# A change to a kernel

A Trainium2 kernel in Tile for eight cores. Each change is traced through the code before it is run; then its result is given, and at the end why.

## The inputs

From the reference program:

~~~python
kernel_name = 'mk_decoder_postln_d1_seqx_r4_b8bfa3'
~~~

The reference program's inputs, by name, type and shape, before any split over the cores:

~~~text
x: bfloat16 [4, 512, 256]
ctx_1024: bfloat16 [4, 512, 256]
L0_attn_w_q: bfloat16 [256, 256]
L0_attn_w_k: bfloat16 [256, 256]
L0_attn_w_v: bfloat16 [256, 256]
L0_attn_w_o: bfloat16 [256, 256]
L0_xattn_w_sim: bfloat16 [768]
L0_xattn_b_sim: bfloat16 [1]
L0_xattn_W_qv: bfloat16 [1024, 256]
L0_xattn_b_qv: bfloat16 [256]
L0_ffn_router_w: bfloat16 [160, 256]
L0_ffn_expert_bias: bfloat16 [160]
L0_ffn_w_gate: bfloat16 [160, 128, 256]
L0_ffn_w_down: bfloat16 [160, 256, 128]
L0_ffn_w_gate_shared: bfloat16 [128, 256]
L0_ffn_w_down_shared: bfloat16 [256, 128]
~~~

## The kernel

This version passes the check below. Parts that the changes do not touch are left out, as marked.

~~~python
from contextlib import ExitStack
from concourse import bass, mybir
F32 = mybir.dt.float32
BF = mybir.dt.bfloat16
I32 = mybir.dt.int32
AF = mybir.ActivationFunctionType
OP = mybir.AluOpType
AX = mybir.AxisListType
P = 128
NE = 160
NCH = 20
EARLY = 9
KH = 32
CAP = 32
def input_shard_spec():
    return {
        "x": (("core_a", "core_b"), None, None),
        "ctx_1024": (("core_a", "core_b"), None, None),
    }
def kernel(tc, ins, outs):
    nc = tc.nc
    out = outs[0]
# ... lines 23 to 26 left out
    with (
        tc.tile_pool(name="const", bufs=1) as const,
        tc.tile_pool(name="wpool", bufs=1) as wpool,
        tc.tile_pool(name="work", bufs=2) as work,
        tc.tile_pool(name="dram", bufs=1, space=bass.MemoryType.DRAM) as dram,
        tc.tile_pool(name="mid", bufs=2) as mid,
        ExitStack() as ps_moe,
        ExitStack() as ps_front,
    ):
        psS = ps_front.enter_context(tc.tile_pool(name="psS", bufs=3, space=bass.MemoryType.PSUM))
        psA = ps_front.enter_context(tc.tile_pool(name="psA", bufs=2, space=bass.MemoryType.PSUM))
        def big():
            return psS.tile([P, 1024], F32, name="big")
        def acc():
            return psA.tile([P, 512], F32, name="acc")
        CH = 4096
        W = wpool.tile([P, NCH * CH], BF, name="W")
        class Arena:
            def __init__(self, lo, hi):
                self.off, self.hi = lo * CH, hi * CH
            def tile(self, shape, dt, parts=P):
                n = 1
                for d in shape:
                    n *= d
                ne = n * (2 if dt == F32 else 1)
                ne += ne % 2
                assert self.off + ne <= self.hi, (self.off, ne, self.hi)
                v = W[0:parts, self.off:self.off + ne]
                self.off += ne
                if dt == F32:
                    v = v.bitcast(F32)
                v = v[:, 0:n]
                if len(shape) == 2:
                    v = v.rearrange("p (a b) -> p a b", a=shape[0])
                elif len(shape) == 3:
                    v = v.rearrange("p (a b c) -> p a b c", a=shape[0], b=shape[1])
                elif len(shape) == 4:
                    v = v.rearrange("p (a b c d) -> p a b c d", a=shape[0], b=shape[1], c=shape[2])
                return v
        arA = Arena(EARLY, 14)
        arX = Arena(14, 18)
        arR = Arena(18, 20)
        x_nat = arA.tile([4, 256], BF)
# ... lines 70 to 72 left out
        def load_nat(q, name):
            t = arA.tile([2, 256], BF)
            q.dma_start(out=t[:], in_=ins[name][:, :].rearrange("(t p) d -> p t d", p=P))
            return t
# ... lines 77 to 79 left out
        def load_wT(name, rows, kk=2, ar=None):
            t = ar.tile([kk, rows], BF) if ar else const.tile([P, kk, rows], BF, name=name + "T")
            nc.sync.dma_start_transpose(out=t[:], in_=ins[name][:, :])
            return t
        woT = load_wT("L0_attn_w_o", 256, ar=arX)
        cT = arX.tile([2, 512], BF)
# ... lines 86 to 89 left out
        c_nat = arX.tile([4, 256], BF)
        nc.scalar.dma_start(out=c_nat[:], in_=ctx[0, :, :].rearrange("(t p) d -> p t d", p=P))
        wqv = arX.tile([8, 256], BF)
        nc.scalar.dma_start(out=wqv[:], in_=ins["L0_xattn_W_qv"][:, :].rearrange("(t p) d -> p t d", p=P))
        ident = arR.tile([P], F32)
# ... lines 95 to 99 left out
        identb = const.tile([P, P], BF, name="identb")
        nc.vector.tensor_copy(identb[:], ident[:])
        wkP = arA.tile([2, 16, 32], BF)
        wqP = arA.tile([2, 16, 32], BF)
        nc.vector.memset(wkP[:], 0.0)
        nc.vector.memset(wqP[:], 0.0)
        vA = arA.tile([4, 16, 17], BF)
        nc.gpsimd.memset(vA[:], 1.0)
        mps = [arA.tile([2, 4, 32], BF) for _ in range(2)]
        for m in mps:
            nc.gpsimd.memset(m[:], 0.0)
        ones_f = arR.tile([P], F32, 1)
        nc.gpsimd.memset(ones_f[:], 1.0)
        ones_b = arR.tile([P], BF, 1)
        nc.gpsimd.memset(ones_b[:], 1.0)
        nhalf = const.tile([P, 2], F32, name="nhalf")
        nc.gpsimd.memset(nhalf[:, 0:2], -0.5)
        x1b = arX.tile([2, 257], BF)
        nc.gpsimd.memset(x1b[:], 1.0)
        onesP = const.tile([P, P], BF, name="onesP")
        nc.gpsimd.memset(onesP[:], 1.0)
        upper = const.tile([P, P], BF, name="upper")
# ... lines 122 to 126 left out
        zrow = const.tile([1, P], BF, name="zrow")
        nc.gpsimd.memset(zrow[:], 0.0)
        hot = const.tile([P, 2], BF, name="hot")
        nc.gpsimd.memset(hot[:], 0.0)
        kiota = const.tile([P, KH], F32, name="kiota")
        nc.gpsimd.iota(kiota[:], pattern=[[1, KH]], base=0, channel_multiplier=0, allow_small_or_imprecise_dtypes=True)
        eid = work.tile([P, 2], I32, name="eid", bufs=1)
        nc.gpsimd.iota(eid[:], pattern=[[P, 2]], base=0, channel_multiplier=1)
        elo = work.tile([P, 2], I32, name="elo", bufs=1)
        nc.vector.tensor_scalar(elo[:], eid[:], 7, None, op0=OP.bitwise_and)
        eidf = work.tile([P, 2], F32, name="eidf", bufs=1)
        nc.vector.tensor_copy(eidf[:], eid[:])
        elof = work.tile([P, 2], F32, name="elof", bufs=1)
        nc.vector.tensor_copy(elof[:], elo[:])
        eoff = const.tile([P, 2, 2], F32, name="eoff")
# ... lines 142 to 145 left out
        row16 = const.tile([P, 1], F32, name="row16")
# ... lines 147 to 150 left out
        wsim_r = const.tile([6, P], BF, name="wsim_r")
        nc.gpsimd.dma_start(out=wsim_r[:], in_=ins["L0_xattn_w_sim"][:].rearrange("(t p) -> t p", p=P))
        bqv = arR.tile([2, 256], BF, 1)
        for r in range(2):
            nc.gpsimd.dma_start(out=bqv[:, r, :], in_=ins["L0_xattn_b_qv"][:].rearrange("(o d) -> o d", o=1))
        ebias = arR.tile([NE], BF, 1)
        nc.gpsimd.dma_start(out=ebias[:], in_=ins["L0_ffn_expert_bias"][:].rearrange("(o d) -> o d", o=1))
        bsim = const.tile([P, 1], BF, name="bsim")
        nc.gpsimd.dma_start(out=bsim[:], in_=ins["L0_xattn_b_sim"][:].rearrange("(o d) -> o d", o=1).to_broadcast([P, 1]))
        wg_all, wd_all = ins["L0_ffn_w_gate"], ins["L0_ffn_w_down"]
        def load_chunk(ch):
            e0 = ch * 8
            c0 = ch * CH
            gT = W[:, c0:c0 + 2048].rearrange("p (k n) -> p k n", k=2)
            dT = W[:, c0 + 2048:c0 + CH].rearrange("p (o n) -> p o n", o=1)
            t1 = nc.sync.dma_start_transpose(out=gT, in_=wg_all[e0:e0 + 8, :, :].rearrange("e i h -> (e i) h"))
            t2 = nc.sync.dma_start_transpose(out=dT, in_=wd_all[e0:e0 + 8, :, :].rearrange("e h i -> (e h) i"))
            return t1, t2
        for ch in range(EARLY):
            load_chunk(ch)
        xT = arA.tile([2, 512], BF)
        def tr_bank(srcs):
            pt = acc()
            ptb = pt[:].bitcast(BF)
            for i, b in enumerate(srcs):
                nc.tensor.transpose(ptb[:, i * P:(i + 1) * P], b, identb[:])
            return ptb
# ... lines 178 to 182 left out
        ptb = tr_bank([wk_n[:, t, kk * P:(kk + 1) * P] for kk in range(2) for t in range(2)])
# ... lines 184 to 186 left out
        ptb = tr_bank([wq_n[:, t, kk * P:(kk + 1) * P] for kk in range(2) for t in range(2)])
# ... lines 188 to 190 left out
        xTo = arA.tile([2, 256], BF)
        nc.vector.tensor_copy(xTo[:], xT[:, :, bass.ds(half * 256, 256)])
        wvT = arA.tile([2, 256], BF)
        ptb = tr_bank([wv_n[:, t, kk * P:(kk + 1) * P] for kk in range(2) for t in range(2)])
        nc.scalar.copy(wvT[:].rearrange("p a b -> p (a b)"), ptb[:, 0:512])
        kT = arA.tile([4, 512], BF)
        qT = arA.tile([4, 256], BF)
        def project(g2):
            pk = big()
            pq = acc()
            for gi in range(2):
                g = g2 * 2 + gi
                for kk in range(2):
                    nc.tensor.matmul(
                        pk[:, gi * 512:(gi + 1) * 512],
                        lhsT=wkP[:, kk, 4 * g:4 * g + 4, :].rearrange("p h e -> p (h e)"),
                        rhs=xT[:, kk, :], start=(kk == 0), stop=(kk == 1),
                    )
                nc.scalar.activation(
                    kT[:, g, :], pk[:, gi * 512:(gi + 1) * 512], AF.Identity, bias=row16[:],
                )
                for kk in range(2):
                    nc.tensor.matmul(
                        pq[:, gi * 256:(gi + 1) * 256],
                        lhsT=wqP[:, kk, 4 * g:4 * g + 4, :].rearrange("p h e -> p (h e)"),
                        rhs=xTo[:, kk, :], start=(kk == 0), stop=(kk == 1),
                    )
                nc.vector.tensor_copy(qT[:, g, :], pq[:, gi * 256:(gi + 1) * 256])
        project(0)
        x_own = arA.tile([2, 256], BF)
        nc.gpsimd.tensor_copy(x_own[:], x_nat[:, bass.ds(half * 2, 2), :])
        qTm = arA.tile([4, 256], BF)
        po = []
        mxs = {}
        def max_step(g, qt, hp2):
            if g not in mxs:
                mxs[g] = work.tile([P, 2, 4], F32, name="mx")
            s = big()
            for hh in range(2):
                j = 2 * hp2 + hh
                nc.tensor.matmul(
                    s[:, hh * 512:(hh + 1) * 512],
                    lhsT=qT[32 * j:32 * j + 32, g, qt * P:(qt + 1) * P],
                    rhs=kT[32 * j:32 * j + 32, g, :], start=True, stop=True,
                    tile_position=(32 * j, 0),
                )
            nc.vector.tensor_reduce(
                out=mxs[g][:, qt, 2 * hp2:2 * hp2 + 2], in_=s[:].rearrange("p (a b) -> p a b", a=2),
                axis=AX.X, op=OP.max, negate=True,
            )
        def max_done(g):
            mp = mps[g % 2]
            nc.vector.tensor_copy(mp[:, :, :, 16], mxs[g][:])
            for qt in range(2):
                nc.tensor.matmul(
                    po[qt][:, 272:400], lhsT=mp[:, qt, :, :].rearrange("p a b -> p (a b)"),
                    rhs=identb[:], start=True, stop=True,
                )
                nc.vector.tensor_tensor(
                    out=qTm[:, g, qt * P:(qt + 1) * P], in0=po[qt][:, 272:400], in1=qT[:, g, qt * P:(qt + 1) * P], op=OP.add,
                )
        pTs = {}
        pTb = [arA.tile([2, 2, 2, 256], BF) for _ in range(3)]
        def soft_scores(g, hp2, kp):
            if kp == 0:
                pTs[g, hp2] = pTb[(2 * g + hp2) % 3]
            pT = pTs[g, hp2]
            s = big()
            for ki in range(2):
                for hh in range(2):
                    j = 2 * hp2 + hh
                    kt = 2 * kp + ki
                    nc.tensor.matmul(
                        s[:, hh * 512 + ki * 256:hh * 512 + (ki + 1) * 256],
                        lhsT=kT[32 * j:32 * j + 32, g, kt * P:(kt + 1) * P],
                        rhs=qTm[32 * j:32 * j + 32, g, :], start=True, stop=True,
                        tile_position=(32 * j, 0),
                    )
            nc.scalar.activation(pT[:, kp].rearrange("p a b c -> p (a b c)"), s[:], AF.Exp)
        def soft_av(g, hp2):
            pT = pTs[g, hp2]
            for hh in range(2):
                h = 4 * g + 2 * hp2 + hh
                for qt in range(2):
                    for kt in range(4):
                        nc.tensor.matmul(
                            po[qt][:, h * 17:(h + 1) * 17],
                            lhsT=pT[:, kt // 2, hh, kt % 2, qt * P:(qt + 1) * P],
                            rhs=vA[:, kt, h, :], start=(kt == 0), stop=(kt == 3),
                        )
        def mstep(n):
            max_step(n // 4, (n % 4) // 2, n % 2)
        def sstep(n):
            soft_scores(n // 4, (n % 4) // 2, n % 2)
            if n % 2 == 1 and n > 1:
                soft_av((n - 2) // 4, ((n - 2) % 4) // 2)
        mstep(0)
        mstep(1)
        project(1)
        pv = big()
        for kt in range(4):
            for kk in range(2):
                nc.tensor.matmul(
                    pv[:, kt * 256:(kt + 1) * 256], lhsT=xT[:, kk, kt * P:(kt + 1) * P],
                    rhs=wvT[:, kk, :], start=(kk == 0), stop=(kk == 1),
                )
        nc.scalar.copy(
            vA[:, :, :, 0:16], pv[:].rearrange("p (t h e) -> p t h e", t=4, e=16),
        )
        mstep(2)
        mstep(3)
        po.extend(acc() for _ in range(2))
        mstep(4)
        max_done(0)
        mstep(5)
        for g in range(4):
            for n in range(4):
                sstep(4 * g + n)
                m = 4 * g + 6 + n
                if n == 3 and g < 3:
                    max_done(g + 1)
                if m < 16:
                    mstep(m)
        soft_av(3, 1)
        oc = arA.tile([2, 256], BF)
        for qt in range(2):
            rs = work.tile([P, 16], F32, name="rs")
            pov = po[qt][:, 0:272].rearrange("p (h e) -> p h e", e=17)
            nc.vector.reciprocal(rs[:], pov[:, :, 16])
            nc.vector.tensor_tensor(
                out=oc[:, qt, :].rearrange("p (h e) -> p h e", e=16), in0=pov[:, :, 0:16],
                in1=rs[:].unsqueeze(2).to_broadcast([P, 16, 16]), op=OP.mult,
            )
        def transpose_rows(src, dst):
            ptb = tr_bank([src[:, qt, kk * P:(kk + 1) * P] for kk in range(2) for qt in range(2)])
            nc.vector.tensor_copy(dst[:].rearrange("p a b -> p (a b)"), ptb[:, 0:512])
        def ln_stats(h):
            mv = work.tile([P, 2, 2], F32, name="mv")
            rstd = work.tile([P, 2], F32, name="rstd")
            for it in range(2):
                st = work.tile([P, 6], F32, name="st")
                nc.vector.bn_stats(out=st[:], in_=h[it])
                nc.vector.bn_aggr(out=mv[:, it, :], in_=st[:])
            nc.gpsimd.tensor_scalar(rstd[:], mv[:, :, 1], 1e-5, None, op0=OP.add)
            nc.gpsimd.tensor_tensor(out=rstd[:], in0=rstd[:], in1=nhalf[:, 0:2], op=OP.pow)
            return mv, rstd
        def ln_out(eng, o, h, mv, rstd, it):
            eng.tensor_scalar(o, h, mv[:, it, 0:1], rstd[:, it:it + 1], op0=OP.subtract, op1=OP.mult)
        ocT = arA.tile([2, 256], BF)
        transpose_rows(oc, ocT)
        hbuf = arX.tile([2, 256], F32)
        x1 = arX.tile([2, 256], F32)
        pw = acc()
        h1 = hbuf
        for qt in range(2):
            for kk in range(2):
                nc.tensor.matmul(
                    pw[:, qt * 256:(qt + 1) * 256], lhsT=ocT[:, kk, qt * P:(qt + 1) * P], rhs=woT[:, kk, :],
                    start=(kk == 0), stop=(kk == 1),
                )
            nc.vector.tensor_tensor(out=h1[:, qt, :], in0=pw[:, qt * 256:(qt + 1) * 256], in1=x_own[:, qt, :], op=OP.add)
        mv, rstd = ln_stats([h1[:, 0, :], h1[:, 1, :]])
        for qt in range(2):
            ln_out(nc.vector, x1b[:, qt, 0:256], h1[:, qt, :], mv, rstd, qt)
        for qt in range(2):
            ln_out(nc.gpsimd, x1[:, qt, :], h1[:, qt, :], mv, rstd, qt)
        wsim = const.tile([P, 6], F32, name="wsim")
        ps = acc()
        psb = ps[:].bitcast(BF)
        nc.tensor.transpose(psb[:, 0:6], wsim_r[:], identb[0:6, 0:6])
        nc.vector.tensor_copy(wsim[:], psb[:, 0:6])
        wsimb = const.tile([P, 6], BF, name="wsimb")
        nc.vector.tensor_copy(wsimb[:], wsim[:])
        bsimf = const.tile([P, 1], F32, name="bsimf")
        nc.vector.tensor_copy(bsimf[:], bsim[:])
        x1T = arX.tile([2, 256], BF)
        transpose_rows(x1b, x1T)
        z = arX.tile([2, 256], BF)
        for kk in range(2):
            nc.vector.tensor_scalar(
                z[:, kk, :], x1T[:, kk, :], wsim[:, 4 + kk:5 + kk], wsim[:, 2 + kk:3 + kk], op0=OP.mult, op1=OP.add,
            )
        pa = acc()
        AT = arX.tile([4, 256], BF)
        mrow = const.tile([P, 2], F32, name="mrow")
        psim = big()
        for it in range(2):
            for kk in range(2):
                nc.tensor.matmul(
                    psim[:, it * 512:(it + 1) * 512], lhsT=z[:, kk, it * P:(it + 1) * P], rhs=cT[:, kk, :],
                    start=(kk == 0), stop=(kk == 1),
                )
        for it in range(2):
            for kk in range(2):
                nc.tensor.matmul(
                    pa[:, it:it + 1], lhsT=x1T[:, kk, it * P:(it + 1) * P], rhs=wsimb[:, kk:kk + 1],
                    start=(kk == 0), stop=(kk == 1),
                )
        nmr = work.tile([P, 2], F32, name="nmr")
        nc.vector.tensor_reduce(
            out=nmr[:], in_=psim[:].rearrange("p (a b) -> p a b", a=2), axis=AX.X, op=OP.max, negate=True,
        )
        nc.vector.scalar_tensor_tensor(
            out=mrow[:], in0=pa[:, 0:2], scalar=bsimf[:], in1=nmr[:], op0=OP.add, op1=OP.subtract,
        )
        mm = work.tile([P, 1], F32, name="mm")
        nc.vector.tensor_tensor(out=mm[:], in0=mrow[:, 0:1], in1=mrow[:, 1:2], op=OP.max)
        pt = acc()
        nc.tensor.transpose(pt[0:1, 0:P], mm[:], ident[:])
        mine = arR.tile([264], F32, 1)
        nc.gpsimd.memset(mine[:], 0.0)
        nc.vector.tensor_reduce(out=mine[:, 257:258], in_=pt[0:1, 0:P], axis=AX.X, op=OP.max)
        nc.tensor.matmul(pt[:, 256:257], lhsT=ones_f[:], rhs=mine[:, 257:258], start=True, stop=True)
        nloc = work.tile([P, 1], F32, name="nloc")
        nc.vector.tensor_scalar(nloc[:], pt[:, 256:257], -1.0, None, op0=OP.mult)
        u = work.tile([P, 2], BF, name="u")
        nc.scalar.activation(u[:], mrow[:], AF.Exp, bias=nloc[:])
        pv2 = acc()
        for it in range(2):
            nc.tensor.matmul(
                pv2[0:1, 0:257], lhsT=u[:, it:it + 1], rhs=x1b[:, it, :], start=(it == 0), stop=(it == 1),
            )
        nc.vector.tensor_copy(mine[:, 0:257], pv2[0:1, 0:257])
        every = arX.tile([8, 264], F32, 1)
# ... lines 415 to 418 left out
        for it in range(2):
            A = arX.tile([512], BF)
            rsum = work.tile([P, 1], F32, name="rsum")
            nc.scalar.activation(A[:], psim[:, it * 512:(it + 1) * 512], AF.Exp, bias=nmr[:, it:it + 1], accum_out=rsum[:])
            rinv = work.tile([P, 1], F32, name="rinv")
# ... lines 424 to 427 left out
        hqT = arX.tile([2, 256], BF)
        xhT = arX.tile([2, 256], BF)
        xcT = arX.tile([2, 256], BF)
# ... lines 431 to 439 left out
        x2 = const.tile([P, 2, 256], F32, name="x2")
        feats = [x1T, hqT, xhT, xcT]
        pf = acc()
        def feat(it, f):
            for kk in range(2):
                nc.tensor.matmul(
                    pf[:, it * 256:(it + 1) * 256], lhsT=feats[f][:, kk, it * P:(it + 1) * P], rhs=wqv[:, 2 * f + kk, :],
                    start=False, stop=(f == 3 and kk == 1 and it == 1),
                )
        nc.tensor.matmul(pf[:], lhsT=ones_b[:], rhs=bqv[:].rearrange("o r d -> o (r d)"), start=True, stop=False)
        for it in range(2):
            for f in range(3):
                feat(it, f)
        pr = arR.tile([2, 264], F32, 1)
        nc.vector.tensor_copy(pr[:], every[:, bass.ds((pid // 2) * 2, 2), :])
        gm = work.tile([1, 1], F32, name="gm")
        nc.vector.tensor_tensor(out=gm[:], in0=pr[:, 0, 257:258], in1=pr[:, 1, 257:258], op=OP.max)
        wgt = work.tile([1, 2], F32, name="wgt")
        nc.vector.tensor_scalar(wgt[:], pr[:, :, 257], gm[:], None, op0=OP.subtract)
        nc.scalar.activation(wgt[:], wgt[:], AF.Exp)
        warm = work.tile([1, 2], F32, name="warm")
        nc.scalar.activation(warm[:, 0:1], wgt[:, 0:1], AF.Sigmoid)
        sw = work.tile([1, 2], F32, name="sw")
        tot = work.tile([1, 1], F32, name="tot")
# ... lines 464 to 468 left out
        for kk in range(2):
# ... lines 470 to 474 left out
        hc = work.tile([P, 2], F32, name="hc")
# ... lines 476 to 479 left out
        for it in range(2):
# ... lines 481 to 484 left out
        mv, rstd = ln_stats([h2[:, 0, :], h2[:, 1, :]])
        for it in range(2):
            ln_out(nc.vector, x2[:, it, :], h2[:, it, :], mv, rstd, it)
        x2b = const.tile([P, 2, 256], BF, name="x2b")
        nc.gpsimd.tensor_copy(x2b[:], x2[:])
        rwT_f = arR.tile([2, NE], F32)
        nc.gpsimd.tensor_copy(rwT_f[:], rwT[:])
        ebf = arR.tile([NE], F32, 1)
        nc.gpsimd.tensor_copy(ebf[:], ebias[:])
        x2Tf = arR.tile([2, 256], F32)
        x2T = const.tile([P, 2, 256], BF, name="x2T")
        pt = acc()
        for it in range(2):
# ... lines 498 to 500 left out
        for it in range(2):
            nc.vector.tensor_copy(x2Tf[:, :, it * P:(it + 1) * P], ptv[:, it])
        for it in range(2):
            nc.scalar.copy(x2T[:, :, it * P:(it + 1) * P], ptv[:, it])
        pl = acc()
        lg = arR.tile([2, NE], F32)
        for it in range(2):
            nc.tensor.matmul(pl[:, it * NE:(it + 1) * NE], lhsT=ones_f[:], rhs=ebf[:], start=True, stop=False)
            for kk in range(2):
                nc.tensor.matmul(
                    pl[:, it * NE:(it + 1) * NE], lhsT=x2Tf[:, kk, it * P:(it + 1) * P], rhs=rwT_f[:, kk, :],
                    start=False, stop=(kk == 1),
                )
            nc.vector.tensor_copy(lg[:, it, :], pl[:, it * NE:(it + 1) * NE])
        eneg = arR.tile([2, NE], F32)
        nc.scalar.activation(eneg[:].rearrange("p a b -> p (a b)"), pl[:, 0:2 * NE], AF.Sigmoid)
        nc.scalar.activation(warm[:, 1:2], eneg[0:1, 0, 0:1], AF.Silu)
        rep = arR.tile([2, NE], F32)
        for it in range(2):
            t8 = work.tile([P, 8], F32, name="t8")
            nc.vector.max(out=t8[:], in_=lg[:, it, :])
            nc.vector.match_replace(out=rep[:, it, :], in_to_replace=t8[:], in_values=lg[:, it, :], imm_value=-3.0e38)
        maskb = const.tile([P, 2, NE], BF, name="maskb")
        nc.vector.tensor_tensor(out=maskb[:], in0=rep[:], in1=lg[:], op=OP.not_equal)
        pn = acc()
        for it in range(2):
# ... lines 527 to 530 left out
        maskc = const.tile([P, 2, NE], BF, name="maskc")
# ... lines 532 to 541 left out
        for hf in range(2):
            OH = const.tile([P, CAP, 2, NE // 2], BF, name=f"OH{hf}")
            OHs.append(OH)
        def build(hf, s0=0, s1=CAP):
            for sl in range(s0, s1):
                nc.vector.tensor_scalar(
                    OHs[hf][:, sl], posm[:, :, hf * 80:(hf + 1) * 80], float(sl + 1), None, op0=OP.is_equal,
                )
        build(0)
        sg2 = arR.tile([2, NE], F32)
        nc.vector.tensor_tensor(out=sg2[:], in0=maskb[:], in1=eneg[:], op=OP.mult)
        ssum = work.tile([P, 2], F32, name="ssum")
# ... lines 554 to 556 left out
        cb = const.tile([P, 2, NE], BF, name="cb")
        for it in range(2):
            nc.vector.tensor_scalar(cb[:, it, :], sg2[:, it, :], ssum[:, it:it + 1], 2.5, op0=OP.mult, op1=OP.mult)
        hl = {}
        def hot_count():
            p = bank()
            for it in range(2):
                nc.tensor.matmul(p[:, 0:1], lhsT=maskb[:, it, 0:P], rhs=onesP[:, 0:1], start=(it == 0), stop=(it == 1))
            for it in range(2):
                nc.tensor.matmul(p[0:32, 1:2], lhsT=maskb[:, it, P:NE], rhs=onesP[:, 0:1], start=(it == 0), stop=(it == 1))
            nc.vector.tensor_scalar(hot[:, 0:1], p[:, 0:1], float(CAP), None, op0=OP.is_gt)
            nc.vector.tensor_scalar(hot[0:32, 1:2], p[0:32, 1:2], float(CAP), None, op0=OP.is_gt)
        def hot_rank():
# ... lines 570 to 573 left out
            rank = work.tile([P, 2], F32, name="rank")
            nc.vector.tensor_copy(rank[:], p[:, 0:2])
            hotf = work.tile([P, 2], F32, name="hotf")
            nc.vector.tensor_copy(hotf[:], hot[:])
            Hf = const.tile([P, 2, KH], F32, name="Hf")
            for c in range(2):
                nc.vector.tensor_scalar(Hf[:, c, :], kiota[:], rank[:, c:c + 1], hotf[:, c:c + 1], op0=OP.is_equal, op1=OP.mult)
            Hb = const.tile([P, 2, KH], BF, name="Hb")
# ... lines 582 to 587 left out
            cwt = mid.tile([P, 512], BF, name="hT", bufs=3)
# ... lines 589 to 592 left out
        hoff = const.tile([1, 2, KH], I32, name="hoff")
        cd = dram.tile([KH, 256], BF, name="cd")
        def hot_list():
# ... lines 596 to 607 left out
            cht = mid.tile([P, 512], BF, name="hT", bufs=3)
# ... lines 609 to 611 left out
        for ch in range(EARLY, NCH):
            for t in load_chunk(ch):
                tc.add_manual_dep(
# ... lines 615 to 619 left out
        psM = ps_moe.enter_context(tc.tile_pool(name="psM", bufs=7, space=bass.MemoryType.PSUM))
        pspy = ps_moe.enter_context(tc.tile_pool(name="pspy", bufs=1, space=bass.MemoryType.PSUM))
        py = pspy.tile([P, 512], F32, name="py")
        nc.tensor.matmul(py[:], lhsT=zrow[:], rhs=x2T[0:1].rearrange("p a b -> p (a b)"), start=True, stop=False)
        def bank():
            return psM.tile([P, 512], F32, name="bank")
        pgs = bank()
        for kk in range(2):
            nc.tensor.matmul(pgs[:, 0:256], lhsT=wgsT[:, kk, :], rhs=x2T[:, kk, :], start=(kk == 0), stop=(kk == 1))
        hs = mid.tile([P, 512], BF, name="hT", bufs=3)
        nc.scalar.activation(hs[:, 0:256], pgs[:, 0:256], AF.Silu)
        for it in range(2):
# ... lines 632 to 634 left out
        NG = 10
        st = {}
        def stA(g):
            OH = OHs[g // 5]
            e0 = (g % 5) * 16
            Xg = mid.tile([P, 2, 16, CAP], BF, name="t2k", bufs=7)
            for hh in range(2):
                pX = bank()
                for it in range(2):
                    nc.tensor.matmul(
                        pX[:], lhsT=x2b[:, it, hh * P:(hh + 1) * P], rhs=OH[:, :, it, e0:e0 + 16],
                        start=(it == 0), stop=(it == 1),
                    )
                nc.scalar.copy(Xg[:, hh].rearrange("p e s -> p s e"), pX[:].rearrange("p (s e) -> p s e", e=16))
            OW = mid.tile([P, 2, 16, CAP], BF, name="t2k", bufs=7)
            for it in range(2):
                nc.vector.tensor_tensor(
                    out=OW[:, it].rearrange("p e s -> p s e"), in0=OH[:, :, it, e0:e0 + 16],
                    in1=cb[:, it, g * 16:(g + 1) * 16].unsqueeze(1).to_broadcast([P, CAP, 16]), op=OP.mult,
                )
            st[g] = [Xg, OW]
        def stB(g):
# ... lines 657 to 666 left out
            hT = mid.tile([P, 512], BF, name="hT", bufs=3)
            nc.scalar.activation(hT[:], pG[:], AF.Silu)
            st[g] = [OW, hT]
        def stC(g):
            OW, hT = st[g]
            yd = mid.tile([P, 4, 256], BF, name="t2k", bufs=7)
# ... lines 673 to 687 left out
            S = mid.tile([P, 4, 256], BF, name="t2k", bufs=7)
# ... lines 689 to 697 left out
            st[g] = [yd, S]
        def stD(g):
            yd, S = st.pop(g)
            for q in range(4):
                for it in range(2):
                    nc.tensor.matmul(
                        py[:, it * 256:(it + 1) * 256], lhsT=S[:, q, it * P:(it + 1) * P], rhs=yd[:, q, :],
                        start=False, stop=False,
                    )
        for i in range(NG + 3):
            if i < NG:
                stA(i)
            if i < 4:
                build(1, 8 * i, 8 * i + 8)
# ... lines 712 to 723 left out
        for k in range(0, KH, 2):
            if k % 4 == 0:
                cbr = mid.tile([P, 4, 256], BF, name="t2k", bufs=7)
# ... lines 727 to 746 left out
            hsil = mid.tile([P, 512], BF, name="hT", bufs=3)
            nc.scalar.activation(hsil[:], pgt[:], AF.Silu)
            hw = mid.tile([P, 512], BF, name="hT", bufs=3)
# ... lines 750 to 764 left out
        mv, rstd = ln_stats([h3[:, 0, :], h3[:, 1, :]])
        for it in range(2):
# ... lines 767 to 780 left out
~~~

## The check

Each version is built for the chip and then run in the instruction-level simulator with its race detector on. The run must end, and the outputs must be finite and agree with the reference within bounds. A version can fail by a data race, a semaphore race, a deadlock, NaN or inf, wrong values, a read of memory that it has not written, or a refusal by the build. The simulator fills memory that was never written with NaN and refuses most reads of bytes that still belong to an earlier tile. Tile gives a tile its slot at its first write; tiles of one tag take their slots in the order in which the code first writes them, while other ready work may be reordered; a deadlock over slots is found when the kernel is built.

## Change 1, to the kernel above

~~~diff
--- before.py
+++ after.py
@@ -220,106 +220,37 @@
         x_own = arA.tile([2, 256], BF)
         nc.gpsimd.tensor_copy(x_own[:], x_nat[:, bass.ds(half * 2, 2), :])
         qTm = arA.tile([4, 256], BF)
-        po = []
-        mxs = {}
-        def max_step(g, qt, hp2):
-            if g not in mxs:
-                mxs[g] = work.tile([P, 2, 4], F32, name="mx")
-            s = big()
-            for hh in range(2):
-                j = 2 * hp2 + hh
-                nc.tensor.matmul(
-                    s[:, hh * 512:(hh + 1) * 512],
-                    lhsT=qT[32 * j:32 * j + 32, g, qt * P:(qt + 1) * P],
-                    rhs=kT[32 * j:32 * j + 32, g, :], start=True, stop=True,
-                    tile_position=(32 * j, 0),
-                )
-            nc.vector.tensor_reduce(
-                out=mxs[g][:, qt, 2 * hp2:2 * hp2 + 2], in_=s[:].rearrange("p (a b) -> p a b", a=2),
-                axis=AX.X, op=OP.max, negate=True,
-            )
-        def max_done(g):
-            mp = mps[g % 2]
-            nc.vector.tensor_copy(mp[:, :, :, 16], mxs[g][:])
-            for qt in range(2):
-                nc.tensor.matmul(
-                    po[qt][:, 272:400], lhsT=mp[:, qt, :, :].rearrange("p a b -> p (a b)"),
-                    rhs=identb[:], start=True, stop=True,
-                )
-                nc.vector.tensor_tensor(
-                    out=qTm[:, g, qt * P:(qt + 1) * P], in0=po[qt][:, 272:400], in1=qT[:, g, qt * P:(qt + 1) * P], op=OP.add,
-                )
-        pTs = {}
         pTb = [arA.tile([2, 2, 2, 256], BF) for _ in range(3)]
-        def soft_scores(g, hp2, kp):
-            if kp == 0:
-                pTs[g, hp2] = pTb[(2 * g + hp2) % 3]
-            pT = pTs[g, hp2]
-            s = big()
-            for ki in range(2):
-                for hh in range(2):
-                    j = 2 * hp2 + hh
-                    kt = 2 * kp + ki
-                    nc.tensor.matmul(
-                        s[:, hh * 512 + ki * 256:hh * 512 + (ki + 1) * 256],
-                        lhsT=kT[32 * j:32 * j + 32, g, kt * P:(kt + 1) * P],
-                        rhs=qTm[32 * j:32 * j + 32, g, :], start=True, stop=True,
-                        tile_position=(32 * j, 0),
-                    )
-            nc.scalar.activation(pT[:, kp].rearrange("p a b c -> p (a b c)"), s[:], AF.Exp)
-        def soft_av(g, hp2):
-            pT = pTs[g, hp2]
-            for hh in range(2):
-                h = 4 * g + 2 * hp2 + hh
-                for qt in range(2):
-                    for kt in range(4):
-                        nc.tensor.matmul(
-                            po[qt][:, h * 17:(h + 1) * 17],
-                            lhsT=pT[:, kt // 2, hh, kt % 2, qt * P:(qt + 1) * P],
-                            rhs=vA[:, kt, h, :], start=(kt == 0), stop=(kt == 3),
-                        )
-        def mstep(n):
-            max_step(n // 4, (n % 4) // 2, n % 2)
-        def sstep(n):
-            soft_scores(n // 4, (n % 4) // 2, n % 2)
-            if n % 2 == 1 and n > 1:
-                soft_av((n - 2) // 4, ((n - 2) % 4) // 2)
-        mstep(0)
-        mstep(1)
-        project(1)
-        pv = big()
-        for kt in range(4):
-            for kk in range(2):
-                nc.tensor.matmul(
-                    pv[:, kt * 256:(kt + 1) * 256], lhsT=xT[:, kk, kt * P:(kt + 1) * P],
-                    rhs=wvT[:, kk, :], start=(kk == 0), stop=(kk == 1),
-                )
-        nc.scalar.copy(
-            vA[:, :, :, 0:16], pv[:].rearrange("p (t h e) -> p t h e", t=4, e=16),
-        )
-        mstep(2)
-        mstep(3)
-        po.extend(acc() for _ in range(2))
-        mstep(4)
-        max_done(0)
-        mstep(5)
-        for g in range(4):
-            for n in range(4):
-                sstep(4 * g + n)
-                m = 4 * g + 6 + n
-                if n == 3 and g < 3:
-                    max_done(g + 1)
-                if m < 16:
-                    mstep(m)
-        soft_av(3, 1)
         oc = arA.tile([2, 256], BF)
-        for qt in range(2):
-            rs = work.tile([P, 16], F32, name="rs")
-            pov = po[qt][:, 0:272].rearrange("p (h e) -> p h e", e=17)
-            nc.vector.reciprocal(rs[:], pov[:, :, 16])
-            nc.vector.tensor_tensor(
-                out=oc[:, qt, :].rearrange("p (h e) -> p h e", e=16), in0=pov[:, :, 0:16],
-                in1=rs[:].unsqueeze(2).to_broadcast([P, 16, 16]), op=OP.mult,
+        ocT = arA.tile([2, 256], BF)
+        hbuf = arX.tile([2, 256], F32)
+        x1 = arX.tile([2, 256], F32)
+        x1T = arX.tile([2, 256], BF)
+        z = arX.tile([2, 256], BF)
+        AT = arX.tile([4, 256], BF)
+        mine = arR.tile([264], F32, 1)
+        nc.gpsimd.memset(mine[:], 0.0)
+        mrow = const.tile([P, 2], F32, name="mrow")
+        nmr = const.tile([P, 2], F32, name="nmr")
+        wsim = const.tile([P, 6], F32, name="wsim")
+        ps = acc()
+        psb = ps[:].bitcast(BF)
+        nc.tensor.transpose(psb[:, 0:6], wsim_r[:], identb[0:6, 0:6])
+        nc.vector.tensor_copy(wsim[:], psb[:, 0:6])
+        wsimb = const.tile([P, 6], BF, name="wsimb")
+        nc.vector.tensor_copy(wsimb[:], wsim[:])
+        bsimf = const.tile([P, 1], F32, name="bsimf")
+        nc.vector.tensor_copy(bsimf[:], bsim[:])
+        def values():
+            pv = big()
+            for kt in range(4):
+                for kk in range(2):
+                    nc.tensor.matmul(
+                        pv[:, kt * 256:(kt + 1) * 256], lhsT=xT[:, kk, kt * P:(kt + 1) * P],
+                        rhs=wvT[:, kk, :], start=(kk == 0), stop=(kk == 1),
+                    )
+            nc.vector.tensor_copy(
+                vA[:, :, :, 0:16], pv[:].rearrange("p (t h e) -> p t h e", t=4, e=16),
             )
         def transpose_rows(src, dst):
             ptb = tr_bank([src[:, qt, kk * P:(kk + 1) * P] for kk in range(2) for qt in range(2)])
@@ -336,81 +267,199 @@
             return mv, rstd
         def ln_out(eng, o, h, mv, rstd, it):
             eng.tensor_scalar(o, h, mv[:, it, 0:1], rstd[:, it:it + 1], op0=OP.subtract, op1=OP.mult)
-        ocT = arA.tile([2, 256], BF)
-        transpose_rows(oc, ocT)
-        hbuf = arX.tile([2, 256], F32)
-        x1 = arX.tile([2, 256], F32)
-        pw = acc()
-        h1 = hbuf
-        for qt in range(2):
+        def attention(exact):
+            qs = qTm
+            po = []
+            mxs = {}
+            pTs = {}
+            def max_step(n):
+                g, qt, hp2 = n // 4, (n % 4) // 2, n % 2
+                if g not in mxs:
+                    mxs[g] = work.tile([P, 2, 4], F32, name="mx")
+                s = big()
+                for hh in range(2):
+                    j = 2 * hp2 + hh
+                    nc.tensor.matmul(
+                        s[:, hh * 512:(hh + 1) * 512],
+                        lhsT=qT[32 * j:32 * j + 32, g, qt * P:(qt + 1) * P],
+                        rhs=kT[32 * j:32 * j + 32, g, :], start=True, stop=True,
+                        tile_position=(32 * j, 0),
+                    )
+                nc.vector.tensor_reduce(
+                    out=mxs[g][:, qt, 2 * hp2:2 * hp2 + 2], in_=s[:].rearrange("p (a b) -> p a b", a=2),
+                    axis=AX.X, op=OP.max, negate=True,
+                )
+            def max_sample(g):
+                mxs[g] = work.tile([P, 2, 4], F32, name="mx")
+                s = big()
+                for qt in range(2):
+                    for j in range(4):
+                        nc.tensor.matmul(
+                            s[:, qt * 512 + j * P:qt * 512 + (j + 1) * P],
+                            lhsT=qT[32 * j:32 * j + 32, g, qt * P:(qt + 1) * P],
+                            rhs=kT[32 * j:32 * j + 32, g, 0:P], start=True, stop=True,
+                            tile_position=(32 * j, 0),
+                        )
+                nc.vector.tensor_reduce(
+                    out=mxs[g][:].rearrange("p a b -> p (a b)"), in_=s[:].rearrange("p (a b) -> p a b", a=8),
+                    axis=AX.X, op=OP.max, negate=True,
+                )
+            def max_done(g):
+                mp = mps[g % 2]
+                nc.vector.tensor_copy(mp[:, :, :, 16], mxs[g][:])
+                for qt in range(2):
+                    nc.tensor.matmul(
+                        po[qt][:, 272:400], lhsT=mp[:, qt, :, :].rearrange("p a b -> p (a b)"),
+                        rhs=identb[:], start=True, stop=True,
+                    )
+                    nc.vector.tensor_tensor(
+                        out=qTm[:, g, qt * P:(qt + 1) * P], in0=po[qt][:, 272:400], in1=qT[:, g, qt * P:(qt + 1) * P],
+                        op=OP.add,
+                    )
+            def soft_av(i):
+                pT = pTs[i]
+                for hh in range(2):
+                    h = 2 * i + hh
+                    for qt in range(2):
+                        for kt in range(4):
+                            nc.tensor.matmul(
+                                po[qt][:, h * 17:(h + 1) * 17],
+                                lhsT=pT[:, kt // 2, hh, kt % 2, qt * P:(qt + 1) * P],
+                                rhs=vA[:, kt, h, :], start=(kt == 0), stop=(kt == 3),
+                            )
+            def soft_step(n):
+                g, hp2, kp = n // 4, (n % 4) // 2, n % 2
+                if kp == 0:
+                    pTs[n // 2] = pTb[(n // 2) % 3]
+                pT = pTs[n // 2]
+                s = big()
+                for ki in range(2):
+                    for hh in range(2):
+                        j = 2 * hp2 + hh
+                        kt = 2 * kp + ki
+                        nc.tensor.matmul(
+                            s[:, hh * 512 + ki * 256:hh * 512 + (ki + 1) * 256],
+                            lhsT=kT[32 * j:32 * j + 32, g, kt * P:(kt + 1) * P],
+                            rhs=qs[32 * j:32 * j + 32, g, :], start=True, stop=True,
+                            tile_position=(32 * j, 0),
+                        )
+                nc.scalar.activation(pT[:, kp].rearrange("p a b c -> p (a b c)"), s[:], AF.Exp)
+                if kp == 1 and n > 1:
+                    soft_av(n // 2 - 1)
+            if exact:
+                po.extend(acc() for _ in range(2))
+                for n in range(5):
+                    max_step(n)
+                max_done(0)
+                max_step(5)
+                for n in range(16):
+                    soft_step(n)
+                    if n % 4 == 3 and n < 12:
+                        max_done(n // 4 + 1)
+                    if n + 6 < 16:
+                        max_step(n + 6)
+            else:
+                max_sample(0)
+                project(1)
+                po.extend(acc() for _ in range(2))
+                max_done(0)
+                soft_step(0)
+                max_sample(1)
+                soft_step(1)
+                values()
+                max_done(1)
+                for n in range(2, 16):
+                    soft_step(n)
+                    if n in (2, 3):
+                        max_sample(n)
+                        max_done(n)
+            soft_av(7)
+            for qt in range(2):
+                pov = po[qt][:, 0:272].rearrange("p (h e) -> p h e", e=17)
+                rs = work.tile([P, 16], F32, name="rs")
+                nc.vector.reciprocal(rs[:], pov[:, :, 16])
+                nc.vector.tensor_tensor(
+                    out=oc[:, qt, :].rearrange("p (h e) -> p h e", e=16), in0=pov[:, :, 0:16],
+                    in1=rs[:].unsqueeze(2).to_broadcast([P, 16, 16]), op=OP.mult,
+                )
+                if not exact:
+                    nc.gpsimd.tensor_scalar(okt[:, qt, :], rs[:], 1e-20, None, op0=OP.is_ge)
+        def after_attention(psim):
+            transpose_rows(oc, ocT)
+            pw = acc()
+            for qt in range(2):
+                for kk in range(2):
+                    nc.tensor.matmul(
+                        pw[:, qt * 256:(qt + 1) * 256], lhsT=ocT[:, kk, qt * P:(qt + 1) * P], rhs=woT[:, kk, :],
+                        start=(kk == 0), stop=False,
+                    )
+                nc.tensor.matmul(
+                    pw[:, qt * 256:(qt + 1) * 256], lhsT=identb[:], rhs=x_own[:, qt, :], start=False, stop=True,
+                )
+            mv, rstd = ln_stats([pw[:, 0:256], pw[:, 256:512]])
+            for qt in range(2):
+                ln_out(nc.vector, x1b[:, qt, 0:256], pw[:, qt * 256:(qt + 1) * 256], mv, rstd, qt)
+            for qt in range(2):
+                ln_out(nc.vector, x1[:, qt, :], pw[:, qt * 256:(qt + 1) * 256], mv, rstd, qt)
+            ptb = tr_bank([x1b[:, qt, kk * P:(kk + 1) * P] for kk in range(2) for qt in range(2)])
             for kk in range(2):
+                nc.vector.tensor_scalar(
+                    z[:, kk, :], ptb[:, kk * 256:(kk + 1) * 256], wsim[:, 4 + kk:5 + kk], wsim[:, 2 + kk:3 + kk],
+                    op0=OP.mult, op1=OP.add,
+                )
+            nc.scalar.copy(x1T[:].rearrange("p a b -> p (a b)"), ptb[:, 0:512])
+            pa = acc()
+            for it in range(2):
+                for kk in range(2):
+                    nc.tensor.matmul(
+                        psim[:, it * 512:(it + 1) * 512], lhsT=z[:, kk, it * P:(it + 1) * P], rhs=cT[:, kk, :],
+                        start=(kk == 0), stop=(kk == 1),
+                    )
+            for it in range(2):
+                for kk in range(2):
+                    nc.tensor.matmul(
+                        pa[:, it:it + 1], lhsT=x1T[:, kk, it * P:(it + 1) * P], rhs=wsimb[:, kk:kk + 1],
+                        start=(kk == 0), stop=(kk == 1),
+                    )
+            for it in range(2):
+                nc.vector.tensor_reduce(
+                    out=nmr[:, it:it + 1], in_=psim[:, it * 512:(it + 1) * 512], axis=AX.X, op=OP.max, negate=True,
+                )
+            nc.vector.scalar_tensor_tensor(
+                out=mrow[:], in0=pa[:, 0:2], scalar=bsimf[:], in1=nmr[:], op0=OP.add, op1=OP.subtract,
+            )
+            mm = work.tile([P, 1], F32, name="mm")
+            nc.vector.tensor_tensor(out=mm[:], in0=mrow[:, 0:1], in1=mrow[:, 1:2], op=OP.max)
+            pt = acc()
+            nc.tensor.transpose(pt[0:1, 0:P], mm[:], ident[:])
+            nc.vector.tensor_reduce(out=mine[:, 257:258], in_=pt[0:1, 0:P], axis=AX.X, op=OP.max)
+            nc.tensor.matmul(pt[:, 256:257], lhsT=ones_f[:], rhs=mine[:, 257:258], start=True, stop=True)
+            nloc = work.tile([P, 1], F32, name="nloc")
+            nc.vector.tensor_scalar(nloc[:], pt[:, 256:257], -1.0, None, op0=OP.mult)
+            u = work.tile([P, 2], BF, name="u")
+            nc.scalar.activation(u[:], mrow[:], AF.Exp, bias=nloc[:])
+            pv2 = acc()
+            for it in range(2):
                 nc.tensor.matmul(
-                    pw[:, qt * 256:(qt + 1) * 256], lhsT=ocT[:, kk, qt * P:(qt + 1) * P], rhs=woT[:, kk, :],
-                    start=(kk == 0), stop=(kk == 1),
-                )
-            nc.vector.tensor_tensor(out=h1[:, qt, :], in0=pw[:, qt * 256:(qt + 1) * 256], in1=x_own[:, qt, :], op=OP.add)
-        mv, rstd = ln_stats([h1[:, 0, :], h1[:, 1, :]])
-        for qt in range(2):
-            ln_out(nc.vector, x1b[:, qt, 0:256], h1[:, qt, :], mv, rstd, qt)
-        for qt in range(2):
-            ln_out(nc.gpsimd, x1[:, qt, :], h1[:, qt, :], mv, rstd, qt)
-        wsim = const.tile([P, 6], F32, name="wsim")
-        ps = acc()
-        psb = ps[:].bitcast(BF)
-        nc.tensor.transpose(psb[:, 0:6], wsim_r[:], identb[0:6, 0:6])
-        nc.vector.tensor_copy(wsim[:], psb[:, 0:6])
-        wsimb = const.tile([P, 6], BF, name="wsimb")
-        nc.vector.tensor_copy(wsimb[:], wsim[:])
-        bsimf = const.tile([P, 1], F32, name="bsimf")
-        nc.vector.tensor_copy(bsimf[:], bsim[:])
-        x1T = arX.tile([2, 256], BF)
-        transpose_rows(x1b, x1T)
-        z = arX.tile([2, 256], BF)
-        for kk in range(2):
-            nc.vector.tensor_scalar(
-                z[:, kk, :], x1T[:, kk, :], wsim[:, 4 + kk:5 + kk], wsim[:, 2 + kk:3 + kk], op0=OP.mult, op1=OP.add,
-            )
-        pa = acc()
-        AT = arX.tile([4, 256], BF)
-        mrow = const.tile([P, 2], F32, name="mrow")
+                    pv2[0:1, 0:257], lhsT=u[:, it:it + 1], rhs=x1b[:, it, :], start=(it == 0), stop=(it == 1),
+                )
+            nc.vector.tensor_copy(mine[:, 0:257], pv2[0:1, 0:257])
+        okt = const.tile([P, 2, 16], BF, name="okt")
+        attention(False)
+        pok = acc()
+        nc.tensor.matmul(
+            pok[0:1, 0:32], lhsT=onesP[:, 0:1], rhs=okt[:].rearrange("p a b -> p (a b)"), start=True, stop=True,
+        )
+        okc = const.tile([1, 1], F32, name="okc")
+        nc.vector.tensor_reduce(out=okc[:], in_=pok[0:1, 0:32], axis=AX.X, op=OP.add)
+        oki = const.tile([1, 1], I32, name="oki")
+        nc.vector.tensor_copy(oki[:], okc[:])
         psim = big()
-        for it in range(2):
-            for kk in range(2):
-                nc.tensor.matmul(
-                    psim[:, it * 512:(it + 1) * 512], lhsT=z[:, kk, it * P:(it + 1) * P], rhs=cT[:, kk, :],
-                    start=(kk == 0), stop=(kk == 1),
-                )
-        for it in range(2):
-            for kk in range(2):
-                nc.tensor.matmul(
-                    pa[:, it:it + 1], lhsT=x1T[:, kk, it * P:(it + 1) * P], rhs=wsimb[:, kk:kk + 1],
-                    start=(kk == 0), stop=(kk == 1),
-                )
-        nmr = work.tile([P, 2], F32, name="nmr")
-        nc.vector.tensor_reduce(
-            out=nmr[:], in_=psim[:].rearrange("p (a b) -> p a b", a=2), axis=AX.X, op=OP.max, negate=True,
-        )
-        nc.vector.scalar_tensor_tensor(
-            out=mrow[:], in0=pa[:, 0:2], scalar=bsimf[:], in1=nmr[:], op0=OP.add, op1=OP.subtract,
-        )
-        mm = work.tile([P, 1], F32, name="mm")
-        nc.vector.tensor_tensor(out=mm[:], in0=mrow[:, 0:1], in1=mrow[:, 1:2], op=OP.max)
-        pt = acc()
-        nc.tensor.transpose(pt[0:1, 0:P], mm[:], ident[:])
-        mine = arR.tile([264], F32, 1)
-        nc.gpsimd.memset(mine[:], 0.0)
-        nc.vector.tensor_reduce(out=mine[:, 257:258], in_=pt[0:1, 0:P], axis=AX.X, op=OP.max)
-        nc.tensor.matmul(pt[:, 256:257], lhsT=ones_f[:], rhs=mine[:, 257:258], start=True, stop=True)
-        nloc = work.tile([P, 1], F32, name="nloc")
-        nc.vector.tensor_scalar(nloc[:], pt[:, 256:257], -1.0, None, op0=OP.mult)
-        u = work.tile([P, 2], BF, name="u")
-        nc.scalar.activation(u[:], mrow[:], AF.Exp, bias=nloc[:])
-        pv2 = acc()
-        for it in range(2):
-            nc.tensor.matmul(
-                pv2[0:1, 0:257], lhsT=u[:, it:it + 1], rhs=x1b[:, it, :], start=(it == 0), stop=(it == 1),
-            )
-        nc.vector.tensor_copy(mine[:, 0:257], pv2[0:1, 0:257])
+        after_attention(psim)
+        flag = nc.values_load(oki[0:1, 0:1], min_val=0, max_val=32 * P)
+        with tc.If(flag < 32 * P, preferred_fallthrough_block=False):
+            attention(True)
+            after_attention(psim)
         every = arX.tile([8, 264], F32, 1)
         with tc.collective(replica_groups=[list(range(8))], shared_outs=[every[:]], sems=1) as cc:
             (recv,) = cc.sems
@@ -502,26 +551,24 @@
             nc.vector.tensor_copy(x2Tf[:, :, it * P:(it + 1) * P], ptv[:, it])
         for it in range(2):
             nc.scalar.copy(x2T[:, :, it * P:(it + 1) * P], ptv[:, it])
-        pl = acc()
-        lg = arR.tile([2, NE], F32)
-        for it in range(2):
-            nc.tensor.matmul(pl[:, it * NE:(it + 1) * NE], lhsT=ones_f[:], rhs=ebf[:], start=True, stop=False)
+        pls = [acc() for _ in range(2)]
+        eneg = arR.tile([2, NE], F32)
+        rep = arR.tile([2, NE], F32)
+        maskb = const.tile([P, 2, NE], BF, name="maskb")
+        for it in range(2):
+            pl = pls[it]
+            nc.tensor.matmul(pl[:, 0:NE], lhsT=ones_f[:], rhs=ebf[:], start=True, stop=False)
             for kk in range(2):
                 nc.tensor.matmul(
-                    pl[:, it * NE:(it + 1) * NE], lhsT=x2Tf[:, kk, it * P:(it + 1) * P], rhs=rwT_f[:, kk, :],
+                    pl[:, 0:NE], lhsT=x2Tf[:, kk, it * P:(it + 1) * P], rhs=rwT_f[:, kk, :],
                     start=False, stop=(kk == 1),
                 )
-            nc.vector.tensor_copy(lg[:, it, :], pl[:, it * NE:(it + 1) * NE])
-        eneg = arR.tile([2, NE], F32)
-        nc.scalar.activation(eneg[:].rearrange("p a b -> p (a b)"), pl[:, 0:2 * NE], AF.Sigmoid)
+            t8 = work.tile([P, 8], F32, name="t8")
+            nc.vector.max(out=t8[:], in_=pl[:, 0:NE])
+            nc.vector.match_replace(out=rep[:, it, :], in_to_replace=t8[:], in_values=pl[:, 0:NE], imm_value=-3.0e38)
+            nc.vector.tensor_tensor(out=maskb[:, it, :], in0=rep[:, it, :], in1=pl[:, 0:NE], op=OP.not_equal)
+            nc.scalar.activation(eneg[:, it, :], pl[:, 0:NE], AF.Sigmoid)
         nc.scalar.activation(warm[:, 1:2], eneg[0:1, 0, 0:1], AF.Silu)
-        rep = arR.tile([2, NE], F32)
-        for it in range(2):
-            t8 = work.tile([P, 8], F32, name="t8")
-            nc.vector.max(out=t8[:], in_=lg[:, it, :])
-            nc.vector.match_replace(out=rep[:, it, :], in_to_replace=t8[:], in_values=lg[:, it, :], imm_value=-3.0e38)
-        maskb = const.tile([P, 2, NE], BF, name="maskb")
-        nc.vector.tensor_tensor(out=maskb[:], in0=rep[:], in1=lg[:], op=OP.not_equal)
         pn = acc()
         for it in range(2):
             nc.tensor.matmul(pn[:, 0:NE], lhsT=onesP[:], rhs=maskb[:, it, :], start=(it == 0), stop=(it == 1))
@@ -544,10 +591,11 @@
             OHs.append(OH)
         def build(hf, s0=0, s1=CAP):
             for sl in range(s0, s1):
-                nc.vector.tensor_scalar(
+                (nc.vector, nc.gpsimd)[hf].tensor_scalar(
                     OHs[hf][:, sl], posm[:, :, hf * 80:(hf + 1) * 80], float(sl + 1), None, op0=OP.is_equal,
                 )
         build(0)
+        build(1)
         sg2 = arR.tile([2, NE], F32)
         nc.vector.tensor_tensor(out=sg2[:], in0=maskb[:], in1=eneg[:], op=OP.mult)
         ssum = work.tile([P, 2], F32, name="ssum")
@@ -707,8 +755,6 @@
         for i in range(NG + 3):
             if i < NG:
                 stA(i)
-            if i < 4:
-                build(1, 8 * i, 8 * i + 8)
             if i == 2:
                 hot_count()
             if i == 3:
~~~

### Trace

1. Hunks in order.
 - Hunk 1 removes the top-level attention, `values` and `wsim` code, and allocates `pTb`, `oc`, `ocT`, `hbuf`, `x1`, `x1T`, `z`, `AT`, `mine` early from `arA`, `arX`, `arR`. `nmr` moves to `const`. `values()` now copies on VectorE.
 - Hunk 2 defines `attention(exact)` with a new `max_sample`, and `after_attention(psim)`. It runs the sampled form, counts `okt` into `oki`, loads `flag`, and wraps the exact form in `tc.If`. Tags touched include `big` (3 slots of 2 banks), `acc` (2 slots of 1 bank) and `mx`.
 - Hunk 3 splits the router logits into `pls[0]` and `pls[1]`, and drops `lg`.
 - Hunk 4 moves `build(1)` to GpSimd, issued whole after `build(0)`.
 - Hunk 5 drops the chunked `build(1, ...)`.

2. Arena space. Do the moved allocations overflow? In `arA`, `qTm`, three `pTb`, `oc` and `ocT` are the same set as before. In `arX`, `hbuf`, `x1`, `x1T`, `z` and `AT` are the same set. In `arR`, `mine` moves and `lg` goes. The assert sees no larger total. `const` grows by `nmr`, `okt` (64 bytes) and two scalars, which is small.

3. First reads of moved names. `mine` is zeroed by `nc.gpsimd.memset(mine[:], 0.0)` before `mine[:, 257:258]` is written. `wsim` comes from `wsim_r` and `identb`, both written earlier. `okt[:, qt, :]` is written for qt 0 and 1, so all 32 columns exist before the `pok` matmul. `vA` ones come from the early memset, and `values()` fills columns 0:16 before the first `soft_av`, which is reached at n = 3. These close.

4. Sampled order by hand. `max_sample(0)` uses group 0 of `qT` and `kT`, made by `project(0)`. `project(1)` takes one `big` and one `acc`. Then `po` takes both `acc` slots at `max_done(0)`, once `pq` has been read out. `soft_step(0)` and `soft_step(1)` need `qTm` group 0, which exists. `max_done(1)` precedes n = 4; n = 2 brings group 2 before n = 8; n = 3 brings group 3 before n = 12. `soft_av(7)` ends it. `pTb[(n // 2) % 3]` gives 0, 1, 2, 0 and so on, and Tile orders the reuse. No `acc` is requested while `po` is live, so no slot cycle appears.

5. `max_sample` banks. With `s = big()`, each tile is [128, 1024] fp32, two 2 KiB banks. The output is `s[:, qt * 512 + j * P:qt * 512 + (j + 1) * P]`.
 - qt = 0: j = 0 writes columns 0:128, j = 1 writes 128:256, j = 2 writes 256:384, j = 3 writes 384:512. All four are in the first bank, on all 128 output partitions.
 - qt = 1: the same four pieces fall in the second bank.
 - The operands are `qT[32 * j:32 * j + 32, ...]` and `kT[32 * j:32 * j + 32, g, 0:P]`, with `tile_position=(32 * j, 0)`. So four different row tiles write one bank back to back.

6. Did the replaced form do this? In `max_step`, hh = 0 writes bank 0 with j = 2·hp2 and hh = 1 writes bank 1 with j = 2·hp2 + 1, so each bank sees one row tile. In `soft_step`, `hh * 512 + ki * 256` keeps each bank to one j while ki runs. The next row tile in a bank comes only after the slot has been read and released. `max_sample` is therefore the only printed place where disjoint row tiles share a bank.

7. Does anything order those four writes? Between them stand only further matmuls on TensorE; the reduce comes after all eight. The Trainium skill's page "TensorE: Matmul & The Clock Gate" says matmuls in different row groups run concurrently, with starts about 4 ns apart. "PSUM — Partial Sum Buffer" says different row tiles may not access the same bank at the same time, and that overlapping ones raise a collision error with at least 4 fp32 columns per matmul. Here each has 128 columns. Tile gives two TensorE instructions in one bank queue order only, and that does not separate row tiles. Disjoint columns do not help, because the bank is the unit. Nothing printed closes this suspicion. It arises first at `max_sample(0)` and again for groups 1, 2 and 3.

8. Numerics of the sample. Subtracting the maximum over 128 of 512 keys can leave positive exponents. A finite sum has a reciprocal well above 1e-20 unless the gap is about 46 or more. If a row falls below, `okt` is 0, the count is under 4096, and the exact form reruns. Counts up to 4096 are exact in fp32. An infinite exponent would need a gap near 88, which nothing printed suggests.

9. `after_attention`. `pw` accumulates two `woT` products and `x_own` through `identb`, with start only at kk = 0 and stop on the identity matmul. The second qt starts after the first group is complete, so clearing the bank's bits is harmless. `bn_stats` and `ln_out` on VectorE read one PSUM tensor each. GpSimd no longer makes `x1`, so it never touches PSUM. The VectorE `z` and ScalarE `x1T` reads of one bank are serialised by Tile. The `acc` sequence (transpose, `pw`, transpose, `pa`, `pt`, `pv2`) never needs more than two live.

10. The `If`. `psim` holds one `big` slot, leaving two. In the exact form each `s` is read by its own reduce or Exp before the slot turns, so two are enough. `mx` for g = 2 is first written at `max_step(8)`, after `max_done(0)`; g = 3 comes at n = 6, after `max_done(1)`. Both fit in two slots. No collective lies inside the branch. How `values_load` and `preferred_fallthrough_block` are built, the Trainium skill does not say.

11. Router. `match_replace` takes `t8` from SBUF and `pl` from PSUM; `not_equal` takes `rep` from SBUF and `pl` from PSUM, so one tensor input is in PSUM each time. `pls[0]` and `pls[1]` are first written in order after `pt`, and `pn` takes the slot freed by `pls[0]`. `lg` has no remaining printed use; lines 532 to 541 are left out.

12. `build(1)`. `(nc.vector, nc.gpsimd)[hf]` sends 32 comparisons on `posm` to GpSimd. The writer of `posm` is left out. `stA(5)` onwards reads `OHs[1]`, ordered by Tile. No defect is seen there.

13. Weighing. The space, slot, first-write and numeric questions close. What remains is `max_sample`: four row tiles write one PSUM bank with nothing to order them, on the always-taken path and before any output. The forecast is a PSUM bank conflict reported as a race. The doubt is whether the detector models row-tile overlap.

Verdict before the run: it fails with a data race (chance of passing: 35 in 100).

### Result

The version failed with a data race.

~~~text
concourse.bass_interp.WorkerRaceCondition: Worker process crashed during simulation: 1 (exit code 1), 2 (exit code 1), 3 (exit code 1), 4 (exit code 1), 5 (exit code 1), 6 (exit code 1), 7 (exit code 1), 8 (exit code 1)
Worker 1 raised bass_rust.PsumBankConflict: PSUM bank conflict (core 0): PE WRITE(big_262) and the earlier PE WRITE(big_262) both use PSUM bank 4, partitions 0-31, and nothing orders them: the earlier instruction is PE instruction #60 and engine PE is only synchronized with PE instructions through #48. PSUM collision: two Tensor Engine matmuls from different row tiles (stationary operands at SBUF partitions 0 and 32, tiling mode 32x128) write the same PSUM bank quadrant (partitions 0-127 and 0-127) without ordering. The PE array runs different row tiles of one tiling mode concurrently; on trn2 [cut]
Prior Instruction I-263 :  PE Matmult out=[dt.float32@big_262_set:[[1024, 128], [1, 128]]] in=[dt.bfloat16@W_121_set+45120:[[81920, 32], [1, 128]], dt.bfloat16@W_121_set+47168:[[81920, 32], [1, 128]]] start_tensor_calc=True stop_tensor_calc=True tile_size=(32, 128) tile_position=(0, 0) ldweights=False  layer=timed_kernel
Current Instruction I-264 :  PE Matmult out=[dt.float32@big_262_set+128:[[1024, 128], [1, 128]]] in=[dt.bfloat16@W_121_set+2666560:[[81920, 32], [1, 128]], dt.bfloat16@W_121_set+2668608:[[81920, 32], [1, 128]]] start_tensor_calc=True stop_tensor_calc=True tile_size=(32, 128) tile_position=(32, 0) ldweights=False  layer=timed_kernel
Prior Instruction Traceback:
File "kernel.py", line 448, in kernel
attention(False)
File "kernel.py", line 362, in attention
max_sample(0)
File "kernel.py", line 297, in max_sample
nc.tensor.matmul(
~~~

## Trying a fix

Step 5 of the trace found it: instructions I-263 and I-264 are j = 0 and j = 1 of max_sample(0), at SBUF partitions 0 and 32, both writing bank 4 of big_262. Each bank needs one row tile, as in max_step.

~~~diff
--- before.py
+++ after.py
@@ -292,17 +292,21 @@
             def max_sample(g):
                 mxs[g] = work.tile([P, 2, 4], F32, name="mx")
-                s = big()
-                for qt in range(2):
-                    for j in range(4):
-                        nc.tensor.matmul(
-                            s[:, qt * 512 + j * P:qt * 512 + (j + 1) * P],
-                            lhsT=qT[32 * j:32 * j + 32, g, qt * P:(qt + 1) * P],
-                            rhs=kT[32 * j:32 * j + 32, g, 0:P], start=True, stop=True,
-                            tile_position=(32 * j, 0),
+                for hp2 in range(2):
+                    s = big()
+                    for qt in range(2):
+                        for hh in range(2):
+                            j = 2 * hp2 + hh
+                            nc.tensor.matmul(
+                                s[:, hh * 512 + qt * P:hh * 512 + (qt + 1) * P],
+                                lhsT=qT[32 * j:32 * j + 32, g, qt * P:(qt + 1) * P],
+                                rhs=kT[32 * j:32 * j + 32, g, 0:P], start=True, stop=True,
+                                tile_position=(32 * j, 0),
+                            )
+                    sv = s[:].rearrange("p (a b) -> p a b", a=2)
+                    for qt in range(2):
+                        nc.vector.tensor_reduce(
+                            out=mxs[g][:, qt, 2 * hp2:2 * hp2 + 2], in_=sv[:, :, qt * P:(qt + 1) * P],
+                            axis=AX.X, op=OP.max, negate=True,
                         )
-                nc.vector.tensor_reduce(
-                    out=mxs[g][:].rearrange("p a b -> p (a b)"), in_=s[:].rearrange("p (a b) -> p a b", a=8),
-                    axis=AX.X, op=OP.max, negate=True,
-                )
             def max_done(g):
                 mp = mps[g % 2]
~~~

Each bank of s now receives only one j, and a slot turns only after its reduces. The four reduces fill all eight maxima from written columns. Each group takes two big tiles in turn instead of one, within three slots, so no slot cycle is expected. The remaining risk is a fault that the early crash hid, in the If, the router or the sampled numerics; it weighs less than the direct repair. Chance of passing: 80 in 100.

The patched version passed the check.

The pass confirms that one `j` per bank satisfies the check and that nothing fails behind the early stop; the patched version was not run on a chip. The patch cures the fault by placement. It gives up the single reduce and single `big()` per group, for four reduces over two tiles, but keeps the 128-key sample. Whether the exact arm ran is not shown.

## Why change 1 failed

The rule is in the message and on the PSUM page of the Trainium skill: different row tiles may not write one bank quadrant at the same time, and disjoint columns do not separate them. Before the change `max_step` protected these scores by giving each bank a single `j`.

A chip would be harmed: the page reports error 1004 measured at four or more fp32 columns per matmul, and these have 128.

The trace in hindsight. The forecast was right. Steps 5, 6 and 7 decided it, and they hold. Step 1 misplaces one removal: hunk 1 adds the early `wsim` code, and hunk 2 removes the old copy. Step 8's gap of about 46 holds for a single key; if all 384 unsampled keys share the gap, about 40 is enough to fall below 1e-20. Neither slip bears on the verdict. The result settles the doubt in step 13 whether the detector models row-tile overlap: it does. Step 12 rested partly on the left-out writer of `posm`, and step 11 on left-out lines for later uses of `lg`. Step 10 left the builder's handling of `values_load` open; the patched version leaves the `If` untouched and passed, so it was built and run there.

To carry over. When matmuls with different row positions in `tile_position` are packed into one PSUM tile, compute the bank of each output and check that unordered row tiles of one tiling mode never share a bank quadrant, even at disjoint columns.
